# A change to a kernel

A Trainium2 kernel in Tile. Each change is traced through the code before it is run; then its result is given, and at the end why.

## The inputs

The reference program's inputs, by name, type and shape:

~~~text
x: float32 [8, 112, 512]
ctx_2048: float32 [8, 375, 512]
L0_attn_W_Q: float32 [16, 128, 512]
L0_attn_W_K: float32 [16, 128, 512]
L0_attn_W_V: float32 [16, 128, 512]
L0_attn_W_O: float32 [16, 512, 128]
L0_xattn_Wq: float32 [512, 512]
L0_xattn_Wg: float32 [512, 512]
L0_xattn_bg: float32 [512]
L0_xattn_Wkv: float32 [1024, 512]
L0_xattn_Wo: float32 [512, 512]
L0_ffn_router_weight: float32 [8, 512]
L0_ffn_router_bias: float32 [8]
L0_ffn_gate_up_proj: float32 [8, 512, 1024]
L0_ffn_gate_up_proj_bias: float32 [8, 1024]
L0_ffn_down_proj: float32 [8, 512, 512]
L0_ffn_down_proj_bias: float32 [8, 512]
~~~

## The kernel

This version passes the check below. Parts that the changes do not touch are left out, as marked.

~~~python
import itertools
import math
from contextlib import ExitStack
import concourse.bass as bass
import concourse.tile as tile
from concourse import mybir
from concourse._compat import with_exitstack
from concourse.masks import make_block_diagonal, make_identity
F32 = mybir.dt.float32
AF = mybir.ActivationFunctionType
I32 = mybir.dt.int32
U32 = mybir.dt.uint32
ALU = mybir.AluOpType
AX = mybir.AxisListType
ET = mybir.EngineType
ORDERED = {ET.PE, ET.DVE, ET.Activation, ET.SP}
P = 128
B, S, D = 8, 112, 512
T = B * S
NT = T // P
HALF = T // 2
C = D // P
NH, DH = 16, 128
G = 4
SC, NSC = 125, 3
XH = 32
E, I = 8, 512
W = 516
XF, XD, XS, XK = 512, 513, 514, 515
NB = T // P
NQ = 4
HB = P // 2
LISTS = (
    (4, slice(0, 1)),
    (5, slice(1, 3)),
    (6, slice(3, 5)),
    (NT, slice(5, 10)),
    (NT, slice(10, 18)),
)
EARLY, PAIRED, STEPS = 5, 13, 18
LISTED = [*range(EARLY), *range(10, 18), *range(EARLY, 10)]
LATE = 5
LANES = [(s % NQ,) for s in range(EARLY)]
LANES += [((1, 2), (3, 0))[s % 2] for s in range(PAIRED - EARLY)]
LANES += [(1,), (2,), (3,), (0,), (1,)]
LN_EPS = 1e-5
X_EPS = 1e-6
ALPHA, LIMIT = 1.702, 7.0
@with_exitstack
def decoder_layer(ctx: ExitStack, tc: tile.TileContext, t_in: dict, out: bass.AP):
    nc = tc.nc
    const = ctx.enter_context(tc.tile_pool(name="const", bufs=1))
    keep = ctx.enter_context(tc.tile_pool(name="keep", bufs=1))
    wts = ctx.enter_context(tc.tile_pool(name="wts", bufs=1))
    small = ctx.enter_context(tc.tile_pool(name="small", bufs=4))
    dram = ctx.enter_context(
        tc.tile_pool(name="dram", bufs=1, space=bass.MemoryType.DRAM)
    )
    psum = ctx.enter_context(
        tc.tile_pool(name="psum", bufs=4, space=bass.MemoryType.PSUM)
    )
    def bank(name: str, tag: str = "mm"):
        return psum.tile([P, 512], F32, tag=tag, name=name)
    slab = [wts.tile([P, C, 512], F32, name=f"slab{i}") for i in range(9)]
    def weights(which: str, i: int, at: int):
        w = slab[at]
        nc.sync.dma_start(out=w.rearrange("p c n -> p (c n)"), in_=t_in[which][i])
        return w
    xe = keep.tile([P, NT, W], F32, tag="xn", name="xn")
# ... lines 70 to 72 left out
    def load_tile(t: int, engine=nc.sync):
        engine.dma_start(out=xn[:, t, :], in_=t_in["x"][t * P : (t + 1) * P, :])
    def load_half(w, i: int, half: int):
        at = slice(half * (C // 2), (half + 1) * (C // 2))
        nc.sync.dma_start(
            out=w[:, at, :].rearrange("p c n -> p (c n)"),
            in_=t_in["wv"][i][:, at.start * 512 : at.stop * 512],
        )
# ... lines 81 to 89 left out
    ident = const.tile([P, P], F32, name="ident")
    make_identity(nc, ident)
    bdmask = const.tile([P, P], F32, name="bdmask")
    make_block_diagonal(nc, bdmask, XH)
    eps = const.tile([P, 1], F32, name="eps")
    nc.vector.memset(eps, LN_EPS)
    def counting(name: str, shape, pattern):
        c = const.tile(shape, F32, name=name)
        nc.gpsimd.iota(
            c,
            pattern=pattern,
            base=0,
            channel_multiplier=0,
            allow_small_or_imprecise_dtypes=True,
        )
        return c
    before = const.tile([P, P], F32, name="before")
# ... lines 107 to 116 left out
    allones = const.tile([P, P], F32, name="allones")
# ... lines 118 to 121 left out
    for i, (_, at) in enumerate(LISTS[:-1]):
        n = at.stop - at.start
        place.append(counting(f"place{i}", [P, n, E], [[1, n], [0, E]]))
    pairs_ = const.tile([P, (PAIRED - EARLY) // 2, 2, E], F32, name="place_paired")
    for half in range(2):
# ... lines 127 to 132 left out
        )
    place.append(pairs_.rearrange("p i q e -> p (i q) e"))
    upto = counting("upto", [P, NT + 1, E], [[0, NT + 1], [T, E]])
    store = dram.tile([(E * NB + 1) * P, W], F32, name="store")
    parts = dram.tile([2 * T + P, D], F32, name="parts")
# ... lines 138 to 150 left out
    gubs = dram.tile([E, 2 * I], F32, name="gubs")
    def turn_biases():
        ps = bank("gubps", "aux")
        nc.tensor.transpose(ps[: 16 * C, :P], gub, ident)
        nc.scalar.copy(gubT, ps[: 16 * C, :P])
        nc.scalar.dma_start(
            out=gubs.rearrange("e (r p) -> (e r) p", p=P), in_=gubT
        )
    def clear(n: int):
        if n < E:
            part = store[n * T : (n + 1) * T, :].rearrange("(b p) w -> p b w", p=P)
            nc.sync.dma_start(
                out=part, in_=blank.unsqueeze(1).broadcast_to([P, NB, W])
            )
        else:
            nc.sync.dma_start(out=store[E * T :, :], in_=blank)
            nc.sync.dma_start(
                out=parts.rearrange("(n p) d -> p n d", p=P),
                in_=blank[:, :D].unsqueeze(1).broadcast_to([P, 2 * NT + 1, D]),
            )
    def transposing(xT, name: str, tiles=range(NT)):
        for t in tiles:
            ps = bank(f"{name}_ps{t}")
# ... lines 174 to 177 left out
            src = ps.rearrange("p (c n) -> p c n", c=C)
            if t % 2 or t and tiles != range(NT):
                nc.scalar.copy(xT[:, :, t * P : (t + 1) * P], src)
            else:
                nc.vector.tensor_copy(xT[:, :, t * P : (t + 1) * P], src)
            yield t
    closing = const.tile([P, 4, NT + LATE], F32, name="closing")
    def closing_stats(i: int, x):
        st = small.tile([P, 6], F32, tag="st", name=f"st_close_{i}")
        nc.vector.bn_stats(st, x)
        nc.vector.bn_aggr(closing[:, 0:2, i], st)
    def closing_roots(a: int, b: int):
        rstd = closing[:, 2, a:b]
        nc.scalar.activation(rstd, closing[:, 1, a:b], AF.Sqrt, bias=eps)
        nc.vector.reciprocal(rstd, rstd)
        nc.vector.scalar_tensor_tensor(
            closing[:, 3, a:b], closing[:, 0, a:b], -1.0, rstd, ALU.mult, ALU.mult
        )
    def closing_scale(i: int, x, by_act: bool):
        off, rstd = closing[:, 3, i : i + 1], closing[:, 2, i : i + 1]
        if by_act:
            nc.scalar.activation(x, x, AF.Identity, scale=rstd, bias=off)
        else:
            nc.vector.tensor_scalar(x, x, rstd, off, ALU.mult, ALU.add)
    def layernorm(t: int, name: str):
        st = small.tile([P, 6], F32, tag="st", name=f"st_{name}_{t}")
        nc.vector.bn_stats(st, xn[:, t, :])
        mv = small.tile([P, 2], F32, tag="mv", name=f"mv_{name}_{t}")
        nc.vector.bn_aggr(mv, st)
        sd = small.tile([P, 1], F32, tag="sd", name=f"sd_{name}_{t}")
        nc.scalar.activation(sd, mv[:, 1:2], AF.Sqrt, bias=eps)
        rstd = small.tile([P, 1], F32, tag="rstd", name=f"rstd_{name}_{t}")
        nc.vector.reciprocal(rstd, sd)
        nc.vector.tensor_scalar(
            xn[:, t, :], xn[:, t, :], mv[:, 0:1], rstd, ALU.subtract, ALU.mult
        )
    def feature_map(dst, ps, tmp):
        nc.vector.tensor_scalar_min(tmp, ps, 0.0)
        nc.scalar.activation(tmp, tmp, AF.Exp)
        nc.vector.scalar_tensor_tensor(dst, ps, 0.0, tmp, ALU.max, ALU.add)
    def project_and_add(aT, w, tag: str, tiles=range(NT), of="mm"):
        for t in tiles:
            ps = bank(f"{tag}_{t}", of)
# ... lines 221 to 232 left out
    xT = keep.tile([P, C, T], F32, tag="xT", name="x0T")
    turned = transposing(xT, "x0T", tiles)
    with tc.tile_pool(name="att", bufs=2) as att:
        low, high = slice(0, C // 2), slice(C // 2, C)
        xs = keep.tile([P, 4, C // 2, HALF], F32, tag="big", name="xs", bufs=2)
        zT = keep.tile([P, G, T], F32, tag="big", name="zT", bufs=2)
# ... lines 239 to 241 left out
        v_buf = [att.tile([S, B, 512], F32, name=f"v{i}", bufs=1) for i in range(2)]
        def combine_tokens(a: int, b: int):
            b11, b12 = xT[:, low, a:b], xT[:, low, HALF + a : HALF + b]
            b21, b22 = xT[:, high, a:b], xT[:, high, HALF + a : HALF + b]
            s1, s2, s3, s4 = (xs[:, i, :, a:b] for i in range(4))
            nc.vector.tensor_sub(s1, b12, b11)
            nc.vector.tensor_sub(s2, b22, s1)
            nc.vector.tensor_sub(s3, b22, b12)
            nc.vector.tensor_sub(s4, b21, s2)
        def combine_weights(out, w1, w2):
            nc.gpsimd.tensor_add(out[:, 0], w2[:, low], w2[:, high])
            nc.gpsimd.tensor_sub(out[:, 1], out[:, 0], w1[:, low])
            nc.gpsimd.tensor_sub(out[:, 2], w1[:, low], w2[:, low])
            nc.gpsimd.tensor_sub(out[:, 3], w1[:, high], out[:, 1])
        def seven(name: str, tag: str, w1, w2, ws, cols, turned_: bool, c11, c12, c21, c22):
# ... lines 257 to 260 left out
            def product(ps, a, b_, start: bool):
                for c in range(C // 2):
                    l, r = (b_, a) if turned_ else (a, b_)
                    nc.tensor.matmul(
                        ps[:rows, :n],
                        l[:, c, :],
                        r[:, c, :],
                        start=start and c == 0,
                        stop=c == C // 2 - 1,
                        skip_group_check=not start,
                    )
# ... lines 272 to 310 left out
        def project_qk(h: int, wq, wk, qk):
            hl = slice(h % G * DH, (h % G + 1) * DH)
            ws = att.tile([P, 4, C // 2, DH], F32, tag="ws", name=f"ws_{h}")
            combine_weights(ws, wq[:, :, hl], wk[:, :, hl])
            q, k = (att.tile([P, T], F32, tag=n, name=f"{n}_{h}") for n in "qk")
# ... lines 316 to 329 left out
        def patterns(h: int, qk):
            pats = []
            for half in range(2):
# ... lines 333 to 342 left out
                p = att.tile([S, 4, S], F32, tag="p", name=f"p_{h}_{half}", bufs=4)
# ... lines 344 to 358 left out
                nm = small.tile([S, 4], F32, tag="nm", name=f"nm_{h}_{half}")
# ... lines 360 to 362 left out
                rs = small.tile([S, 4], F32, tag="rs", name=f"rs_{h}_{half}")
                nc.vector.tensor_reduce(rs, p, AX.X, ALU.add)
                nc.vector.reciprocal(rs, rs)
                nc.vector.tensor_mul(p, p, rs.unsqueeze(2).broadcast_to([S, 4, S]))
                pats.append(p)
            return pats
        def mix(h: int, pats):
            hl, v = h % G, v_buf[h // G % 2]
            for half, p in enumerate(pats):
# ... lines 372 to 376 left out
                pT = att.tile([S, HALF], F32, tag="pT", name=f"pT_{h}_{half}")
# ... lines 378 to 392 left out
        def combine_values(w1, w2, at, engine=nc.vector):
            ws = [slab[i].rearrange("p (a c) n -> p a c n", a=2)[:, a] for i in at for a in (0, 1)]
            nc.vector.tensor_add(ws[0], w2[:, low], w2[:, high])
            nc.vector.tensor_sub(ws[1], ws[0], w1[:, low])
            engine.tensor_sub(ws[2], w1[:, low], w2[:, low])
            yield ws
            nc.vector.tensor_sub(ws[3], w1[:, high], ws[1])
# ... lines 400 to 426 left out
        for h in range(NH + 1):
# ... lines 428 to 450 left out
            if h < NH:
                pats = patterns(h, qk)
            if h % G == 0 and h:
                if h == 2 * G:
                    (ws,) = combine_values(wv1, wv2, (0, 3))
# ... lines 456 to 461 left out
    rw = const.tile([P, C, E], F32, name="rw")
    nc.scalar.dma_start(out=rw.rearrange("p c e -> p (c e)"), in_=t_in["rw"])
    rb = const.tile([P, E], F32, name="rb")
    nc.scalar.dma_start(out=rb, in_=t_in["rb"].partition_broadcast(P))
    rows = const.tile([P, NT, 2], I32, name="rows")
    nc.gpsimd.iota(
        xe[:, :, XK],
        pattern=[[P, NT]],
        base=0,
        channel_multiplier=1,
        allow_small_or_imprecise_dtypes=True,
    )
    def route(t: int):
        x2T = side.tile([P, C, P], F32, tag="x2T", name=f"x2T_{t}")
# ... lines 476 to 487 left out
        def piece(name: str, n: int, dtype=F32):
            return small.tile([P, n], dtype, tag=name, name=f"{name}_{t}")
# ... lines 490 to 539 left out
    es = const.tile([P, STEPS], F32, name="es")
    eb = const.tile([P, 3, STEPS], I32, name="eb")
    taken = const.tile([P, len(LISTS) + 1, E + 1], F32, name="taken")
    nc.vector.memset(taken, 0.0)
    jumps = [const.tile([P, E], F32, name=f"jump_{i}") for i in range(len(LISTS))]
    ends_ = [const.tile([P, E + 1], F32, name=f"ends_{i}") for i in range(len(LISTS))]
# ... lines 546 to 548 left out
    def list_blocks(i: int):
        t, steps = LISTS[i]
        n = steps.stop - steps.start
        last = i == len(LISTS) - 1
        of_expert = 2 * NB if last else NB
        had = taken[:, i, :]
        def each(name: str):
            return const.tile([P, E], F32, name=f"{name}_{i}")
        def per_step(e_row):
            return e_row.unsqueeze(1).broadcast_to([P, n, e_row.shape[1]])
        if not last:
            begun = first_rows if t == NT else first_rows[:, :, 2::2]
            cmp = const.tile([P, *begun.shape[1:]], F32, name=f"cmp_{i}")
            nc.vector.tensor_tensor(
                cmp,
                upto[:, t, :].unsqueeze(2).broadcast_to(begun.shape),
                begun,
                ALU.is_gt if t == NT else ALU.is_ge,
            )
            total = each("total")
            nc.vector.tensor_reduce(total, cmp[:, :, 1::2] if t == NT else cmp, AX.X, ALU.add)
            if t == NT:
                totals["halves"] = each("halves")
                nc.vector.tensor_reduce(totals["halves"], cmp, AX.X, ALU.add)
# ... lines 573 to 583 left out
        past = const.tile([P, n, E], F32, name=f"past_{i}")
# ... lines 585 to 590 left out
        blk = const.tile([P, n], F32, name=f"blk_{i}")
# ... lines 592 to 604 left out
        def changed(now, then, half=None):
            on = slice(0, P) if half is None else slice(half * HB, (half + 1) * HB)
            a, b = es[on, now], es[on, then]
            nc.vector.tensor_tensor(
                eb[on, 2, now], a, b.broadcast_to(a.shape), ALU.not_equal
            )
# ... lines 611 to 617 left out
    side = ctx.enter_context(tc.tile_pool(name="side", bufs=1))
    xblk = [side.tile([P, W], F32, name=f"xblk{i}") for i in range(NQ)]
    chains = []
    def tick():
        for chain in list(chains):
            if next(chain, "done") == "done":
                chains.remove(chain)
    def settle(n: int):
        while len(chains) > n:
            tick()
    with tc.tile_pool(name="cross", bufs=2) as cr:
# ... lines 629 to 636 left out
        bg = const.tile([P, C], F32, name="bg")
        nc.sync.dma_start(out=bg, in_=t_in["bg"])
        contexts = {}
        keys_of = [cr.tile([SC, NSC, 512], F32, name=f"kf{i}", bufs=1) for i in range(2)]
        values = [
            cr.tile([SC, NSC, NH, XH + 1], F32, name=f"values{i}", bufs=1) for i in range(2)
# ... lines 643 to 645 left out
        def load_context(b: int):
            cT = cr.tile([P, C, SC * NSC], F32, tag="cT", name=f"cT_{b}")
            nc.sync.dma_start(
                out=cT, in_=t_in["ctxT"][b].rearrange("(c p) s -> p c s", p=P)
            )
            contexts[b] = cT
# ... lines 652 to 659 left out
        def make_room(of_sums, of_ends):
            room["sums"] = [
                of_sums[:, i * 8 * SC : (i + 1) * 8 * SC].rearrange(
                    "p (a c n) -> p a c n", a=4, c=C // 2
                )
                for i in range(2)
            ]
            room["ends"] = [of_ends[:SC, i * 512 : (i + 1) * 512] for i in range(2)]
        def blocks_of(n: int):
            one, two = (contexts[b][:, :, sc * SC : (sc + 1) * SC] for b, sc in pairs[n])
            return one[:, low], two[:, low], one[:, high], two[:, high]
        def prepare_pair(n: int):
            if n < len(pairs):
                b11, b12, b21, b22 = blocks_of(n)
                t = room["sums"][n % 2]
                nc.gpsimd.tensor_sub(t[:, 0], b12, b11)
                nc.gpsimd.tensor_sub(t[:, 1], b22, t[:, 0])
                nc.gpsimd.tensor_sub(t[:, 2], b22, b12)
                nc.gpsimd.tensor_sub(t[:, 3], b21, t[:, 1])
        def project_pair(n: int):
# ... lines 680 to 683 left out
            def grouped(x):
                return x.rearrange("p (h e) -> p h e", h=NH)
            def product(ps, x, w, start: bool):
                for c in range(C // 2):
                    nc.tensor.matmul(
                        ps,
                        x[:, c, :],
                        w[:, c, :],
                        start=start and c == 0,
                        stop=c == C // 2 - 1,
                        skip_group_check=not start,
                    )
            def mapped(k, name: str):
                tmp = cr.tile([SC, 512], F32, tag="tmp", name=f"{name}_{n}")
                nc.vector.tensor_scalar_min(tmp, k, 0.0)
                nc.scalar.activation(tmp, tmp, AF.Exp)
                nc.vector.scalar_tensor_tensor(k, k, 0.0, tmp, ALU.max, ALU.add)
# ... lines 701 to 706 left out
            nc.vector.tensor_add(k1, e1, pb)
            if n != 1:
                prepare_pair(n + 1)
            yield
            product(pa, t[:, 1], wkvs[1], False)
            nc.scalar.copy(e2, pa)
            product(pc, t[:, 0], wkvs[0], True)
            nc.vector.tensor_add(k2, e2, pc)
            mapped(k1, "one")
            yield
            product(pa, t[:, 2], wkvs[2], False)
            nc.scalar.copy(e1, pa)
            nc.vector.tensor_add(v2, grouped(e1), grouped(pc))
            product(pd, b22, wkvs[3], True)
            nc.vector.tensor_add(k2, k2, pd)
            product(pa, t[:, 3], wv[:, high], False)
            nc.scalar.copy(v1, grouped(pa))
            mapped(k2, "two")
        def summarize(b: int):
            kf, vs = keys_of[b % 2], values[b % 2]
            bdkv = cr.tile([P, C, P], F32, tag="bdkv", name=f"bdkv_{b}")
            bdks = cr.tile([P, C, P], F32, tag="bdks", name=f"bdks_{b}")
            ps = bank(f"sumps_{b}", "aux")
            sums = ps[:, : C * (XH + 1)].rearrange("p (g e) -> p g e", g=C)
            for g in range(C):
                for sc in range(NSC):
                    for j in range(C):
                        h = g * C + j
                        nc.tensor.matmul(
                            sums[j * XH : (j + 1) * XH, g, :],
                            kf[:, sc, h * XH : (h + 1) * XH],
                            vs[:, sc, h, :],
                            start=(sc == 0),
                            stop=(sc == NSC - 1),
                        )
            nc.vector.tensor_mul(
                bdks,
                bdmask.unsqueeze(1).broadcast_to([P, C, P]),
                sums[:, :, XH:].broadcast_to([P, C, P]),
            )
            nc.vector.tensor_mul(
                bdkv.rearrange("p g (j e) -> p g j e", j=C),
                bdmask.rearrange("p (j e) -> p j e", j=C)
                .unsqueeze(1)
                .broadcast_to([P, C, C, XH]),
                sums[:, :, :XH].unsqueeze(2).broadcast_to([P, C, C, XH]),
            )
            return bdkv, bdks
        def attend(b: int, bdkv, bdks, qf, gate):
            rows = slice(b * S, (b + 1) * S)
            dps = bank(f"dps_{b}", "aux")
            nps = bank(f"nps_{b}", "aux")
            for ps, w in ((dps, bdks), (nps, bdkv)):
                for g in range(C):
                    nc.tensor.matmul(
                        ps[:, g * S : (g + 1) * S],
                        w[:, g, :],
                        qf[:, g, rows],
                        start=True,
                        stop=True,
                    )
            z = cr.tile([P, C, S], F32, tag="z", name=f"z_{b}")
            zf = z.rearrange("p g s -> p (g s)")
            nc.vector.tensor_scalar_add(zf, dps[:, : C * S], X_EPS)
            nc.vector.reciprocal(zf, zf)
            nc.vector.tensor_mul(zf, zf, nps[:, : C * S])
            nc.vector.tensor_mul(gate[:, :, rows], gate[:, :, rows], z)
        load_context(0)
        load_context(1)
        make_room(
            slab[3].rearrange("p c n -> p (c n)"), slab[2].rearrange("p c n -> p (c n)")
        )
        prepare_pair(0)
        for n in range(2):
            for _ in project_pair(n):
                pass
        load_context(2)
        wxq, wxg = weights("wxq", 0, 1), weights("wxg", 0, 0)
        wxo = weights("wxo", 0, 8)
        xT = keep.tile([P, C, T], F32, tag="xT", name="x1T")
        for _ in transposing(xT, "x1T"):
            pass
        qf = keep.tile([P, C, T], F32, tag="big", name="qf", bufs=2)
        gate = keep.tile([P, C, T], F32, tag="big", name="gate", bufs=2)
        for n, w in (("xq", wxq), ("xg", wxg)):
            for g in range(C):
                for half in range(2):
                    cols = slice(half * HALF, (half + 1) * HALF)
                    ps = bank(f"{n}ps_{g}_{half}")
                    for c in range(C):
                        nc.tensor.matmul(
                            ps[:, :HALF],
                            w[:, c, g * P : (g + 1) * P],
                            xT[:, c, cols],
                            start=(c == 0),
                            stop=(c == C - 1),
                        )
                    if n == "xq":
                        tmp = cr.tile([P, HALF], F32, tag="tmp", name=f"qt_{g}_{half}")
                        feature_map(qf[:, g, cols], ps[:, :HALF], tmp)
                    else:
                        nc.scalar.activation(
                            gate[:, g, cols], ps[:, :HALF], AF.Sigmoid, bias=bg[:, g : g + 1]
                        )
        biases = keep.tile([P, NQ, 2 * I], F32, tag="xT", name="biases")
        free = biases.rearrange("p q n -> p (q n)")[:, 2 * I :]
        make_room(free, free[:, 16 * SC :])
        more_biases = side.tile([P, 2 * D], F32, name="more_biases")
        nc.gpsimd.memset(biases[:, 0, :], 0.0)
        nc.gpsimd.memset(free[:, 16 * SC :], 0.0)
        nc.gpsimd.memset(more_biases, 0.0)
        blocks = store.rearrange("(n p) w -> n p w", p=P)
        halves = store.rearrange("(n p) w -> n p w", p=HB)
        inside = "clamped where it is computed"
        def listed(what: int, s: int, half: int, engine, most: int):
            return nc.values_load(
                eb[half * HB : half * HB + 1, what, LISTED[s] : LISTED[s] + 1],
                engines=[engine],
                min_val=0,
                max_val=most,
                skip_runtime_bounds_check_because=inside,
            )
        def part_of(s: int, i: int):
            paired = len(LANES[s]) > 1
            if s >= PAIRED:
                return slice(0, P), LANES[s][0] in (0, 2)
            return (slice(i * HB, (i + 1) * HB) if paired else slice(0, P)), i
        experts_of = {}
        def fetch_inner(s: int, parts_=None, of=(0, 1)):
            chosen = experts_of.setdefault(s, {})
            parts_ = range(len(LANES[s])) if parts_ is None else parts_
            for i in parts_:
                if i in chosen:
                    continue
                _, half = part_of(s, i)
                e = listed(0, s, half, ET.SP, E - 1)
                chosen[i] = e, listed(2, s, half, ET.SP, 1) if s >= EARLY else None
            for k in of:
                n = ("wg", "wu")[k]
                for i in parts_:
                    e, cond = chosen[i]
                    nc.sync.dma_start(
                        out=slab[3 * LANES[s][i] + k].rearrange("p c n -> p (c n)"),
                        in_=t_in[n][bass.ds(e, 1)].rearrange("o p n -> (o p) n"),
                        cond=cond,
                    )
        def fetch_down(s: int, parts_=None):
            for i in range(len(LANES[s])) if parts_ is None else parts_:
                e, cond = experts_of[s][i]
                nc.sync.dma_start(
                    out=slab[3 * LANES[s][i] + 2].rearrange("p c n -> p (c n)"),
                    in_=t_in["wd"][bass.ds(e, 1)].rearrange("o p n -> (o p) n"),
                    cond=cond,
                )
        flat = biases.rearrange("p q n -> p (q n)")
        def inner_bias(s: int):
            return flat[:, s % 3 * 2 * I : (s % 3 + 1) * 2 * I]
        def down_bias(s: int):
            at = s % 2 * D
            if s % 4 < 2:
                return flat[:, 6 * I + at : 6 * I + at + D]
            return more_biases[:, at : at + D]
        def fetch_biases(s: int, queue=nc.scalar, engine=ET.Activation):
            for i in range(len(LANES[s])):
                on, half = part_of(s, i)
                e = listed(0, s, half, engine, E - 1)
                for to, of in ((inner_bias(s), gubs), (down_bias(s), t_in["db"])):
                    to_ = to[on.start : on.stop : XH]
                    queue.dma_start(
                        out=to_, in_=of[bass.ds(e, 1), :].broadcast_to(to_.shape)
                    )
        def spread_biases(s: int):
            for b in (inner_bias(s), down_bias(s)):
                nc.vector.stream_shuffle(b, b, [0] * XH)
        def fetch_tokens(s: int):
            xb = xblk[s % len(xblk)]
            paired = len(LANES[s]) > 1
            for i in range(len(LANES[s])):
                n = listed(1, s, i, ET.Pool, E * NB * (2 if paired else 1))
                if paired:
                    to, of = xb[i * HB : (i + 1) * HB], halves
                else:
                    to, of = xb, blocks
                nc.gpsimd.dma_start(
                    out=to, in_=of[bass.ds(n, 1)].rearrange("o p w -> (o p) w")
                )
            return xb
        def close(t: int):
            added = project_and_add(gate, wxo, "xops", (t,), "aux")
            next(added)
            if t == NT - 2:
                yield
            next(added)
            layernorm(t, "ln2")
            yield
            if t < LISTS[2][0] - 1:
                yield
            yield from route(t)
            for i, (n, steps_) in enumerate(LISTS):
                if t == n - 1:
                    if n == NT and i == 2:
                        yield
                    list_blocks(i)
                    if i == 0:
                        fetch_inner(0)
                        fetch_down(0)
                    if i == 1:
                        fetch_inner(1, of=(0,))
                    if i < 3:
                        ahead_x.extend(
                            fetch_tokens(s) for s in range(steps_.start, min(steps_.stop, NQ))
                        )
        nums = const.tile([P, STEPS], I32, name="nums")
        keys = const.tile([P, STEPS], F32, name="keys")
        others = const.tile([P, LATE], I32, name="others")
        def transposed_block(name: str, src, pool, tag: str):
            ps = bank(f"{name}_ps", "aux")
            for c in range(C):
                nc.tensor.transpose(
                    ps[:, c * P : (c + 1) * P], src[:, c * P : (c + 1) * P], ident
                )
            out = pool.tile([P, C, P], F32, tag=tag, name=name)
            nc.scalar.copy(out.rearrange("p c n -> p (c n)"), ps)
            return out
        def start(s: int, *home):
            xb = ahead_x.pop(0)
            st = {"x": xb, "bias": inner_bias(s)}
            st["bT"] = transposed_block(f"bT_{s}", xb, *home)
            nc.vector.tensor_copy(keys[:, s : s + 1], xb[:, XK : XK + 1])
            st["first"] = small.tile([P, 1], F32, tag="is_first", name=f"is_first_{s}")
            nc.vector.tensor_tensor(
                st["first"], xb[:, XF : XF + 1], es[:, LISTED[s] : LISTED[s] + 1], ALU.is_equal
            )
            st["score"] = small.tile([P, 1], F32, tag="score", name=f"score_{s}")
            nc.vector.scalar_tensor_tensor(
                st["score"],
                xb[:, XD : XD + 1],
                st["first"],
                xb[:, XS : XS + 1],
                ALU.mult,
                ALU.add,
            )
            st["num"] = nums[:, s : s + 1]
            nc.vector.scalar_tensor_tensor(
                st["num"], st["first"], float(T), xb[:, XK : XK + 1], ALU.mult, ALU.add
            )
            st["late"] = s - (STEPS - LATE)
            if st["late"] >= 0:
                at = small.tile([P, 1], F32, tag="other_at", name=f"other_at_{s}")
                nc.vector.scalar_tensor_tensor(
                    at, st["first"], -float(T), xb[:, XK : XK + 1], ALU.mult, ALU.add
                )
                st["other"] = others[:, st["late"] : st["late"] + 1]
                nc.vector.tensor_scalar(
                    st["other"], at, float(T), float(2 * T), ALU.add, ALU.min
                )
            return st
        def parts_of(s: int):
            n = P // len(LANES[s])
            return [(slice(i * n, (i + 1) * n), q) for i, q in enumerate(LANES[s])]
        def products(s: int, st, k: int, chunks=range(C)):
            if chunks[0] == 0:
                st["ps", k] = bank(f"gups_{s}_{k}")
            ps = st["ps", k]
            for c in chunks:
                for rows_, q in parts_of(s):
                    nc.tensor.matmul(
                        ps[rows_],
                        st["bT"][:, c, rows_],
                        slab[3 * q + k][:, c, :],
                        start=(c == 0),
                        stop=(c == C - 1),
                    )
        prepare_pair(2)
        ahead_x = []
        in_order = ctx.enter_context(tc.manual_schedule(engines=ORDERED))
        for b in range(B):
            if b + 1 < B:
                ns = (3 * b // 2 + 2,) if b % 2 == 0 else (3 * (b + 1) // 2, 3 * (b + 1) // 2 + 1)
                work = itertools.chain.from_iterable(
                    itertools.chain(project_pair(n), (None,)) for n in ns
                )
            else:
                fetch_inner(1, of=(1,))
                for s in range(2):
                    fetch_biases(s, nc.sync, ET.SP)
                fetch_down(1)
                fetch_inner(2)
                sums = summarize(b)
                tick()
                products(0, steps[0], 0)
                attend(b, *sums, qf, gate)
                tick()
                products(0, steps[0], 1)
                tick()
                steps.append(start(1, cr, "bdkv"))
                spread_biases(0)
                last = close(NT - 1)
                next(last)
                settle(0)
                chains.append(last)
                spread_biases(1)
                products(1, steps[1], 0)
                tick()
                products(1, steps[1], 1, range(2))
                tick()
                products(1, steps[1], 1, range(2, C))
                continue
            next(work, None)
            tick()
            sums = summarize(b)
            tick()
            if next(work, 0) is None:
                tick()
            attend(b, *sums, qf, gate)
            tick()
            if next(work, 0) is None:
                tick()
            if b == B - 2:
                steps = [start(0, side, "bT")]
            if 0 < b < B - 1:
                chains.append(close(b - 1))
                tick()
            for _ in work:
                tick()
            if b + 3 < B:
                load_context(b + 3)
    with tc.tile_pool(name="moe", bufs=2, reuse_waits="tile") as moe:
        for tag in ("bT", "aT"):
            for i in range(2):
                moe.tile([P, C, P], F32, tag=tag, name=f"{tag}_{-1 - i}")
        slab.extend(
            moe.tile([P, C, 512], F32, name=f"slab{i}", bufs=1) for i in range(9, 12)
        )
        sums = keep.tile([P, C, T], F32, tag="big", name="sums", bufs=2)
        sums = sums.rearrange("p c n -> p (c n)")
        seconds = keep.tile([P, NT, D], F32, tag="big", name="seconds", bufs=2)
        def project(s: int, st, k: int):
            if s > 1:
                products(s, st, k)
            ps = st["ps", k]
            a = moe.tile([P, I], F32, tag=f"gu{k}", name=f"gu_{s}_{k}", bufs=2 - k)
            nc.vector.tensor_add(a, ps, st["bias"][:, k * I : (k + 1) * I])
            if k == 0:
                nc.vector.tensor_scalar_min(a, a, LIMIT)
                st["g"] = a
            else:
                nc.vector.tensor_scalar(a, a, LIMIT, -LIMIT, ALU.min, ALU.max)
                nc.vector.scalar_tensor_tensor(
                    st["g"], st["g"], st["score"], st["sg"], ALU.mult, ALU.mult
                )
                nc.vector.scalar_tensor_tensor(
                    st["g"], a, 1.0, st["g"], ALU.add, ALU.mult
                )
        def gate_sigmoid(s: int, st):
            sg = st["sg"] = moe.tile([P, I], F32, tag="sg", name=f"sg_{s}", bufs=1)
            nc.scalar.activation(sg, st["g"], AF.Sigmoid, scale=ALPHA)
        def down(s: int, st):
            ps = bank(f"yps_{s}", "aux")
            for c in range(C):
                for rows_, q in parts_of(s):
                    nc.tensor.matmul(
                        ps[rows_],
                        st["aT"][:, c, rows_],
                        slab[3 * q + 2][:, c, :],
                        start=(c == 0),
                        stop=(c == C - 1 and s < STEPS - 1),
                    )
            if s == STEPS - 1:
                finish(ps, st)
                return
            y = st["y"]
            nc.vector.tensor_add(y, y, ps)
            if s < STEPS - 2:
                nc.gpsimd.indirect_dma_start(
                    out=parts,
                    out_offset=bass.IndirectOffsetOnAxis(ap=st["num"], axis=0),
                    in_=y,
                    in_offset=None,
                )
            if s == STEPS - LATE - 1:
                gather(steps[s + 1])
            if s == STEPS - 3:
                for late in steps[STEPS - LATE + 1 :]:
                    gather(late)
        def begin_result(s: int):
            st = steps[s]
            y = st["y"] = moe.tile([P, D], F32, tag="y", name=f"y_{s}", bufs=5)
            bias = down_bias(s)
            nc.scalar.activation(bias, bias, AF.Copy, scale=st["score"])
            nc.scalar.activation(y, st["x"][:, :D], AF.Copy, scale=st["first"])
            nc.gpsimd.tensor_add(y, y, bias)
        def add_own(st, engine=nc.vector):
            engine.tensor_add(st["sum"], st["sum"], st["y"])
        def gather(st):
            st["sum"] = sums[:, st["late"] * D : (st["late"] + 1) * D]
            nc.gpsimd.indirect_dma_start(
                out=st["sum"],
                out_offset=None,
                in_=parts,
                in_offset=bass.IndirectOffsetOnAxis(ap=st["other"], axis=0),
            )
        def write(st):
            i = st["late"]
            put = nc.gpsimd.indirect_dma_start(
                out=out,
                out_offset=bass.IndirectOffsetOnAxis(ap=places[:, i : i + 1], axis=0),
                in_=st["sum"],
                in_offset=None,
                bounds_check=T - 1,
                oob_is_err=False,
            )
            if i:
                tc.declare_no_dep(put.ins, group="late", reason="rows differ")
            tc.add_to_no_dep_group("late", put.ins)
        def close_tiles():
            for t in range(NT):
                engine = nc.vector if t < 4 else nc.gpsimd
                engine.tensor_add(xn[:, t, :], xn[:, t, :], seconds[:, t, :])
                closing_stats(t, xn[:, t, :])
                if t in (1, 2):
                    yield
            yield
            closing_roots(0, NT)
            for t in range(NT):
                closing_scale(t, xn[:, t, :], t > 2)
                nc.sync.dma_start(out=out[t * P : (t + 1) * P, :], in_=xn[:, t, :])
                if t == 2:
                    yield
                    yield
        def close_steps(*several, by_act=False):
            late = [(NT + s - (STEPS - LATE), steps[s]) for s in several]
            for i, st in late:
                closing_stats(i, st["sum"])
            closing_roots(late[0][0], late[-1][0] + 1)
            for i, st in late:
                closing_scale(i, st["sum"], by_act)
        again = small.tile([P, LATE], F32, tag="again", name="again", bufs=1)
        nc.vector.memset(again, 0.0)
        places = small.tile([P, LATE], I32, tag="places", name="places", bufs=1)
        diag = sums[:, LATE * D + 4 * P : LATE * D + 5 * P]
        def find_again(j: int):
            a = STEPS - LATE
            n = j - a
            ps = bank(f"keys_{j}", "aux")
            nc.tensor.matmul(ps[:, :P], allones, diag, start=True, stop=True)
            same = sums[:, LATE * D : LATE * D + n * P].rearrange("p (i k) -> p i k", i=n)
            nc.vector.tensor_tensor(
                same,
                ps[:, :P].unsqueeze(1).broadcast_to([P, n, P]),
                keys[:, a:j].unsqueeze(2).broadcast_to([P, n, P]),
                ALU.is_equal,
            )
            twice = small.tile([P, LATE], F32, tag="twice", name=f"twice_{j}")
            nc.vector.tensor_reduce(twice[:, :n], same, AX.X, ALU.add)
            nc.vector.tensor_add(again[:, :n], again[:, :n], twice[:, :n])
            if j == STEPS - 1:
                nc.vector.scalar_tensor_tensor(
                    places, again, float(T + P), keys[:, a:], ALU.mult, ALU.add
                )
                steps[j]["same"] = same[:, n - 1, :]
        def finish(ps, st):
            before_ = steps[STEPS - 2]
            nc.tensor.matmul(ps, st["same"], before_["y"], start=False, stop=True)
            nc.vector.tensor_add(st["sum"], st["sum"], ps)
            close_steps(STEPS - 2, STEPS - 1)
        def fetch_next(s: int, fetch):
            todo = {}
            for q in LANES[s]:
                n = next((n for n in range(s + 1, STEPS) if q in LANES[n]), None)
                if n is not None:
                    todo.setdefault(n, []).append(LANES[n].index(q))
            for n in sorted(todo):
                fetch(n, sorted(todo[n]))
        for s in range(STEPS + 1):
            st = steps[s] if s < STEPS else None
            before_ = steps[s - 1] if s else None
            if s == 0:
                fetch_inner(3)
            if st:
                project(s, st, 0)
                if 1 < s < STEPS - 1:
                    tick()
            if before_:
                before_["aT"] = transposed_block(f"aT_{s - 1}", before_["g"], moe, "aT")
            if s and s + 1 < STEPS:
                steps.append(start(s + 1, moe, "bT"))
            if st:
                gate_sigmoid(s, st)
                begin_result(s)
                if s + len(xblk) < STEPS:
                    ahead_x.append(fetch_tokens(s + len(xblk)))
            if s == STEPS:
                settle(0)
                close_steps(*range(STEPS - LATE, STEPS - 2), by_act=True)
            if s + 1 < STEPS:
                if s + 2 < STEPS:
                    fetch_biases(s + 2)
                if s + 1 > STEPS - LATE:
                    nc.vector.tensor_scalar_mul(diag, ident, keys[:, s + 1 : s + 2])
                if s == 2:
                    settle(0)
            if st:
                project(s, st, 1)
                tick()
                if s == 0:
                    fetch_down(2)
                    fetch_down(3)
                if s == 2:
                    fetch_inner(EARLY)
                elif s != 1:
                    fetch_next(s, fetch_inner)
            if STEPS - LATE <= s < STEPS - 1:
                find_again(s + 1)
            if 0 < s < STEPS - 1:
                spread_biases(s + 1)
            if before_:
                down(s - 1, before_)
            if s == STEPS - 1:
                for late in steps[STEPS - LATE : STEPS - 2]:
                    add_own(late, nc.gpsimd)
                add_own(before_)
                add_own(st)
            if before_:
                if s == STEPS - 3:
                    chains.append(close_tiles())
                if s != STEPS - 3:
                    tick()
                if s == PAIRED:
                    for t in range(NT):
                        for k, to in ((1, xn), (0, seconds)):
                            nc.sync.dma_start(
                                out=to[:, t, :],
                                in_=parts[k * T + t * P : k * T + (t + 1) * P, :],
                            )
                fetch_next(s - 1, fetch_down)
            if s == STEPS:
                for st in steps[STEPS - LATE :]:
                    write(st)
def _blocks(a):
    n = a.shape[0]
    return a.reshape(n, C, P, 512).transpose(0, 2, 1, 3).reshape(n, P, C * 512)
def _laid_out(i):
    def columns(a):
        return a.reshape(D, -1, 512).transpose(1, 0, 2)
    w_q, w_k, w_v = (
        i[f"L0_attn_W_{n}"].reshape(NH * DH, D).transpose(1, 0) for n in "QKV"
    )
    gu, gub = i["L0_ffn_gate_up_proj"], i["L0_ffn_gate_up_proj_bias"]
    return {
        "x": i["x"].reshape(T, D),
        "ctxT": i["ctx_2048"].transpose(0, 2, 1),
        "wq": _blocks(columns(w_q)),
        "wk": _blocks(columns(w_k)),
        "wv": _blocks(columns(w_v)),
        "wo": _blocks(i["L0_attn_W_O"].transpose(0, 2, 1).reshape(NH // G, G * DH, D)),
        "wkv": _blocks(columns(i["L0_xattn_Wkv"].transpose(1, 0))),
        "wxq": _blocks(i["L0_xattn_Wq"].transpose(1, 0)[None]),
        "wxg": _blocks(i["L0_xattn_Wg"].transpose(1, 0)[None]),
        "wxo": _blocks(i["L0_xattn_Wo"].transpose(1, 0)[None]),
        "bg": i["L0_xattn_bg"].reshape(C, P).transpose(1, 0),
        "rw": i["L0_ffn_router_weight"].reshape(E, C, P).transpose(2, 1, 0).reshape(P, C * E),
        "rb": i["L0_ffn_router_bias"],
        "wg": _blocks(gu[:, :, 0::2]),
        "wu": _blocks(gu[:, :, 1::2]),
        "gub": gub.reshape(E, C, P, 2).transpose(2, 0, 3, 1).reshape(P, E * 2 * C),
        "wd": _blocks(i["L0_ffn_down_proj"]),
        "db": i["L0_ffn_down_proj_bias"],
    }
def kernel(**inputs):
    import numpy as _np
    import concourse.bacc as _bacc
    from concourse.bass_utils import run_bass_kernel_spmd as _run
    nc = _bacc.Bacc("TRN2", target_bir_lowering=False, num_devices=1)
    arrays, args = {}, {}
    for name, a in _laid_out({k: _np.asarray(v) for k, v in inputs.items()}).items():
        a = _np.ascontiguousarray(a)
        arrays[f"in_{name}_dram"] = a
        args[name] = nc.dram_tensor(
            f"in_{name}_dram", a.shape, mybir.dt.from_np(a.dtype), kind="ExternalInput"
        ).ap()
    out = nc.dram_tensor("out_dram", (T, D), F32, kind="ExternalOutput").ap()
    with tile.TileContext(nc) as tc:
        decoder_layer(tc, args, out)
    r = _run(nc, [arrays], core_ids=[0])
    return r.results[0]["out_dram"].reshape(B, S, D)
~~~

## The check

Each version is built for the chip and then run in the instruction-level simulator with its race detector on. The run must end, and the outputs must be finite and agree with the reference within bounds. A version can fail by a data race, a semaphore race, a deadlock, NaN or inf, wrong values, a read of memory that it has not written, or a refusal by the build. The simulator fills memory that was never written with NaN and refuses most reads of bytes that still belong to an earlier tile. Tile gives a tile its slot at its first write; tiles of one tag take their slots in the order in which the code first writes them, while other ready work may be reordered; a deadlock over slots is found when the kernel is built.

## Change 1, to the kernel above

~~~diff
--- before.py
+++ after.py
@@ -904,7 +904,7 @@
             yield from route(t)
             for i, (n, steps_) in enumerate(LISTS):
                 if t == n - 1:
-                    if n == NT and i == 2:
+                    if i == 3:
                         yield
                     list_blocks(i)
                     if i == 0:
@@ -1194,7 +1194,7 @@
             if st:
                 gate_sigmoid(s, st)
                 begin_result(s)
-                if s + len(xblk) < STEPS:
+                if s != 1 and s + len(xblk) < STEPS:
                     ahead_x.append(fetch_tokens(s + len(xblk)))
             if s == STEPS:
                 settle(0)
@@ -1209,6 +1209,8 @@
             if st:
                 project(s, st, 1)
                 tick()
+                if s == 1:
+                    ahead_x.append(fetch_tokens(s + len(xblk)))
                 if s == 0:
                     fetch_down(2)
                     fetch_down(3)
~~~

### Trace

1. The diff, hunk by hunk.
 - Hunk 1, in `close(t)`: the guard `n == NT and i == 2` becomes `i == 3`. It controls a `yield` just before `list_blocks(i)`. Buffers reached later: `es`, `eb`, `taken`, and the `const` tiles of that call.
 - Hunk 2, in the moe loop: `ahead_x.append(fetch_tokens(s + len(xblk)))` is skipped at s = 1. The buffer is `xblk[5 % 4]`, which is `xblk[1]`, and the index column is `LISTED[5]`.
 - Hunk 3: the skipped call reappears at s = 1, after `project(s, st, 1)` and `tick()`. No shape, tag or operand changes.

2. When do the old and new guards fire? LISTS has n = 4, 5, 6, 7, 7 for i = 0 to 4 (T = 896, NT = 7). At i = 2, n is 6, so the old guard never held. The new guard sits inside `if t == n - 1`, so it holds only at t = 6. `close(6)` gains exactly one yield, before lists 3 and 4; `close(0..5)` are unaltered.

3. Who needs lists 3 and 4? `LISTED = [*range(EARLY), *range(10, 18), *range(EARLY, 10)]` maps steps 0-4 to columns 0-4, steps 5-12 to columns 10-17 (list 4), and steps 13-17 to columns 5-9 (list 3). Columns 0-4 come from lists 0-2, which `close(3..5)` make. `settle(0)` finishes those before `chains.append(last)`. The first step at risk is therefore step 5.

4. Ticks of `last`. `next(last)` runs to the yield after `layernorm`. `if t < LISTS[2][0] - 1` is 6 < 5, false, so no second yield. `route` is left out; call its yields R. `list_blocks` is a plain call, so before the change both lists run in tick R+1, and now in tick R+2.
 Ticks after the append: 1 and 2 at b = 7, around `products(1, steps[1], 1, range(2))`; 3 at s = 0 after `project(0, st, 1)`; 4 at s = 1 after `project(1, st, 1)`; 5 at s = 1 after `down(0, ...)`; 6 at s = 2 after `project(2, st, 0)`.

5. Does `fetch_tokens(5)` now read column 10 of `eb` before it is written? In the old code the call followed `begin_result(1)`, between ticks 3 and 4. That version read `eb[..., 1, 10]` validly, and the printed writers of these columns are in `list_blocks`, so R+1 is at most 3. Now the lists run by tick R+2, at most 4, and the moved call stands directly after tick 4. The writer still precedes the reader in code order, so the tracked dependency is a RAW one. The delay and the move match.

6. Other readers in the widened gap, tick 3 to tick 4:
 - s = 0: `fetch_next(0, fetch_inner)` looks for lane 0 next, at step 4; it reads column 4, list 2, with `cond` None since 4 < EARLY.
 - s = 0: `fetch_biases(2)`, and s = 1: `fetch_biases(3)`, read columns 2 and 3.
 - s = 1: `start(2)` reads `es` column 2.
 - s = 1: `fetch_next(0, fetch_down)` uses `experts_of[4]`, filled at s = 0.
 None touches columns 5-17.

7. Readers after tick 4. At s = 2, `fetch_tokens(6)` reads column 11 and `fetch_inner(EARLY)` reads column 10, both later than tick 4. `fetch_next(1, fetch_down)` at s = 2 picks step 5, whose `experts_of` entry was just made. `fetch_biases(5)` comes at s = 3, `start(5)` at s = 4. Columns 5-9 serve steps 13 and later, first fetched long after that. The second tick at s = 1 is not even needed.

8. `ahead_x` order. Lists 0-2 append 0, then 1 and 2, then 3 (`min(5, 4)`). s = 0 appends 4, s = 1 appends 5 (now later), s = 2 appends 6. `start(2)` pops at s = 1 before the append and takes step 2's entry. `start(5)` pops at s = 4. FIFO order stays intact.

9. Is `xblk[1]` overwritten too early? Its users for step 1 are `start(1)` and `begin_result(1)`'s `st["x"][:, :D]`; both precede the moved DMA, as before. `st["first"]` and `st["score"]` are separate small tiles. Later is only safer here, and step 5's consumer is three iterations away.

10. Could the delay close a wait cycle? DVE, ACT, PE and SP keep code order. `list_blocks` now follows project(1)'s DVE work, which needs PSUM, biases and `sg`, none made from lists 3 or 4. A conservative WAR on `eb` would make DVE wait for the SP loads of columns 2-4 and the ACT loads of columns 2 and 3; these come earlier. On Pool, not ordered, `fetch_tokens(5)` needs `eb`, `xblk[1]` and `store`. The Trainium skill's DMA page requires a reader of an earlier DMA's bytes to wait for its semaphore; Tile emits that wait for `store` through tracked accesses, since the call follows every route.

11. Slots. The printed tiles of `list_blocks` come from `const`, entered in `ctx`, so running later crosses no pool exit. If an unseen line takes a bank, at tick 4 the `gups_1` banks have been consumed by `project` and `aT_0` and `bT_2` by their copies, so none is held waiting for the list.

12. Weighing. The riskiest access is `fetch_tokens(5)` reading list 4's `eb`, closed by the moved line after the `tick()` at s = 1, given R at most 2 as the old order requires. What remains open is only in the hidden parts of `route` and `list_blocks`. The forecast is a pass.

Verdict before the run: it passes the check (chance of passing: 88 in 100).

### Result

The version passed the check.

## Why change 1 passed

A near version read memory that it had not written, or went out of bounds:

~~~text
RuntimeError: Attempt to read data for sbuf tensor eb_2161 (id: 243) accessed memory that's uninitialized
~~~

From that version to this one:

~~~diff
--- before.py
+++ after.py
@@ -1195,5 +1195,5 @@
                 gate_sigmoid(s, st)
                 begin_result(s)
-                if s + len(xblk) < STEPS:
+                if s != 1 and s + len(xblk) < STEPS:
                     ahead_x.append(fetch_tokens(s + len(xblk)))
             if s == STEPS:
@@ -1210,4 +1210,6 @@
                 project(s, st, 1)
                 tick()
+                if s == 1:
+                    ahead_x.append(fetch_tokens(s + len(xblk)))
                 if s == 0:
                     fetch_down(2)
~~~

The place most easily broken is the first token fetch that needs the last list: `fetch_tokens(5)` reads `eb` at `LISTED[5]`, column 10, which belongs to `slice(10, 18)`, made in `close(6)` by `list_blocks(4)`. With `if i == 3: yield` both last lists come one `tick()` later. The base made the call just after `begin_result(1)`, between the ticks after `project(0, st, 1)` and `project(1, st, 1)`. The changed version makes it right after the second of these, so one added yield is matched by one added tick.

The near version differs only in lacking that move, and stops with `eb_2161` "uninitialized". The message names neither column nor reader; the printed order makes column 10 in `fetch_tokens(5)` the likely one, since the other `eb` reads up to there use columns 0-4. The base was protected by its dead guard: `n == NT and i == 2` never holds, as list 2 has n = 6.

The deciding rule comes from the code and the message: Tile orders a read only after writes that the code has already issued, so `values_load` must stand after its list's writer. The pass settles nothing about the chip.

The trace in hindsight. Step 5 decided it: one later yield, one later tick, with the call directly after it. Two misplaced items, both in step 6: it lists "`fetch_next(0, fetch_down)`" under "the widened gap, tick 3 to tick 4". That call follows `down(0, ...)` and the second tick of s = 1, so it comes after tick 5. It also lists "`fetch_biases(2)`" there, though that call stands before `project(0, st, 1)` at s = 0 and so before tick 3. Neither call reads a column from 5 to 17.

The other tick counts, `LISTED` columns, lanes and `ahead_x` order recount correctly. The yields of `route` are left out. The base bounds R at 2 or less; the near failure, read as `fetch_tokens(5)`, makes R exactly 2, so the lists run in tick 4. Steps 10 and 11 rested partly on the unseen `route` and `list_blocks`; the pass settles their deadlock and slot doubts for the checker.

To carry over. When a yield is added to a generator that writes a table, count the ticks up to the first reader of each column and check that the reader's call stands after the tick that now issues the write.
